# A change to a kernel

A Trainium2 kernel in raw Bass. Each change is traced through the code before it is run; then its result is given, and at the end why.

## The inputs

The reference program's inputs, by name, type and shape:

~~~text
x: float32 [16, 256, 256]
itok_B_0_6: int32 [16]
L0_cond_down_w: float32 [8, 256, 128]
L0_cond_down_b: float32 [8, 128]
L0_cond_up_w: float32 [8, 128, 256]
L0_cond_up_b: float32 [8, 256]
L0_cond_ln_g: float32 [8, 256]
L0_cond_ln_b: float32 [8, 256]
L0_ffn_gate_w: float32 [256, 8]
L0_ffn_gate_b: float32 [8]
L0_ffn_sh_w1: float32 [256, 1024]
L0_ffn_sh_b1: float32 [1024]
L0_ffn_sh_w2: float32 [1024, 256]
L0_ffn_sh_b2: float32 [256]
L0_ffn_ew1: float32 [8, 256, 1024]
L0_ffn_eb1: float32 [8, 1024]
L0_ffn_ew2: float32 [8, 1024, 256]
L0_ffn_eb2: float32 [8, 256]
~~~

## The kernel

This version passes the check below. Parts that the changes do not touch are left out, as marked.

~~~python
import itertools
from contextlib import ExitStack
import concourse.bass as bass
from concourse import mybir
F32 = mybir.dt.float32
F16 = mybir.dt.float16
BF16 = mybir.dt.bfloat16
I32 = mybir.dt.int32
U32 = mybir.dt.uint32
ALU = mybir.AluOpType
ACT = mybir.ActivationFunctionType
AX = mybir.AxisListType
B, S, D = 16, 256, 256
NE, I = 8, 1024
P = 128
NP = B // 2
TS = 256
NF = 2 * B * S // TS
NX = NF - 1 + NE
HS = TS // 2
CAP = B * S + TS
ROWS = NE * CAP + TS
RH = 2 * D + 8
RP = RH + 8
EXPMASK = 0x7F800000
TINY = 1e-30
NOWHERE = 1 << 20
NM = NE + 4
FIRST = -7
NS = 4 * NP
def base(p):
    return 7 * p // 2 + FIRST
def at(s, o):
    return [p for p in range(NP) if s - base(p) == o]
def then(s, o):
    return [p for p in range(NP) if s - base(p) == o + (p < NP - 2) + (p < PT)]
UNITS = [(NE, 0), (NE, 1)] + [(r, m) for r in range(NE) for m in range(2)]
NU = len(UNITS)
EARLY = 4
PT = 2
PACE = 6
MIX = 2 * NF - NX - 1
TILE = list(range(MIX)) + [k for j in range(NX - NF) for k in (NF + j, MIX + j)] + [NF - 1]
LAST = NX - 1
SPREAD = {NP - 2: 49, NP - 1: 56}
READ = MIX - (NX - MIX) - 1
DONE = 23
def blocks(n):
    return 2 if TILE[n] < NF else 1
def cell(k, n):
    return slice(k * NX + TILE[n], k * NX + TILE[n] + 1)
def parts(n):
    if n == LAST:
        return (0, range(6)), (1, range(2)), (0, range(6, 8)), (1, range(2, 8))
    return tuple((j, range(8)) for j in range(blocks(n)))
def upto(n):
    return sum(blocks(k) for k in range(n))
def seen(p, hi):
    return p + 1 + (p > 0 or hi == 4)
def turns(p):
    return 16 * 4 * len(range(p % 3 + (3 if p % 3 < PT else 0), p + 1, 3))
def late(n, c, d):
    return [u for u in range(EARLY, NU) if 4 * n + c - PACE * (u - EARLY) == d]
def adaln_moe(nc, x, xt, ids, wpack, vecs, gnb, gate_w, gate_b, w1, w2, b1, b2, out):
    ctx = ExitStack()
    with ctx:
        def sb(name, shape, dt):
            return ctx.enter_context(nc.sbuf_tensor(name, shape, dt))
        def sem(name):
            return ctx.enter_context(nc.semaphore(name))
        xs_d = nc.dram_tensor("xs_rows", (ROWS, RH // 2), I32, kind="Internal").ap()
        wreg = sb("wreg", [P, NE * 4096], F32)
        hf = sb("hf", [P, 4, 512], F32)
        hh = sb("hh", [P, 2, 4096], F16)
        hl = sb("hl", [P, 2, 4096], F16)
        stage = sb("stage", [P, 2, 2048], F32)
        xT16 = sb("xT16", [P, 3, 2048], F16)
        b2w = sb("b2w", [P, 2, 2, D], F32)
        b2t = sb("b2t", [P, 3, D], F32)
        b2s = sb("b2s", [P, D], F32)
        prm = sb("prm", [P, NE + 1, 16], F32)
        prmr = sb("prmr", [P, NE, 16], F32)
        prme = sb("prme", [P, 3, 16], F32)
        ident = sb("ident", [P, P], F32)
        b1t = sb("b1t", [P, NE + 1, 8], F32)
        mxa = sb("mxa", [P, NM], F32)
        sm = sb("sm", [P, 20], F32)
        xgm = sb("xgm", [P, 6, 2, 4], F32)
        wsel = sb("wsel", [P, 4, 3, 2], F32)
        etab = sb("etab", [1, 5 * NX + 2 * NE], I32)
        we = wreg[:, :].bitcast(F16)
        weu = we.rearrange("p (e m h n) -> p e m h n", e=NE, m=2, h=2)
        wsh = weu[:, NE - 1, :, :, :]
        def carve(first, end, *sizes):
            ends = list(itertools.accumulate(sizes, initial=first))
            assert ends[-1] <= end, (ends[-1], end)
            return [wreg[:, a:a + n] for a, n in zip(ends, sizes)]
        SLOT = [4096 * i for i in range(NE + 1)]
        xT_, wpk_, zT_, st_, mv_, rs_, gnb_t, gw_, gwh_, gb, mxs, mxd, onesf, idt_, ones_, tri_, half, r_kt = carve(
            SLOT[2], SLOT[3], 1536, 1540, 512, 24, 16, 48, 32, 16, 16, NE, NM, NM, P, B, 64, 64, 4, NX)
        ups_, gbs_, Mp_, r_iota, base_, Lg_, MX_, EX_, ix_, MQ_, PQ_, pos_, rw_, mgs = carve(
            SLOT[3], SLOT[4], 768, 2048, 64, NE, 16, 64, 64, 64, 64, 128, 64, 24, 32, 4)
        yb_, k_iota, e_iota, j_iota, ltri_, t0_, t3_, zpad_ = carve(
            SLOT[4], 19360, 2048, NX, NE + 1, 32, 64, 160, 2 * NX, RH)
        xr_, acc_ = carve(19360, SLOT[7], 6 * RP, 6144)
        tg_, ge_ = carve(SLOT[3] + 3412, SLOT[4], NX * NE, 2 * P)
        lw_ = ge_[:, 0:64]
        eq_ = ge_[:, 64:128]
        xT = xT_.rearrange("p (s n) -> p s n", s=3)
        wpk = wpk_[:, 0:1539].rearrange("p (s n) -> p s n", s=3)
        zT = zT_.rearrange("p (s n) -> p s n", s=2)
        st = st_.rearrange("p (i a) -> p i a", a=6)
        mv = mv_.rearrange("p (r i a) -> p r i a", r=2, a=2)
        rs = rs_.rearrange("p (r k i) -> p r k i", r=2, k=6)
        gw = gw_.rearrange("p (k e) -> p k e", k=2)
        gwh = gwh_.bitcast(F16).rearrange("p (k n) -> p k n", k=2)
        idt = idt_[0:1, :].bitcast(I32)
        ups = ups_.rearrange("p (s d) -> p s d", s=3)
        gbs = gbs_.rearrange("p (s q d) -> p s q d", s=4, q=2)
        yb = yb_.rearrange("p (r b n) -> p r b n", r=2, b=2)
        ones, tri = ones_.bitcast(F16), tri_.bitcast(F16)
        Mp = Mp_.bitcast(F16).rearrange("p (r k e) -> p r k e", r=2, e=NE)
        base16 = base_.bitcast(F16)[0:1, 0:32].rearrange("p (i e) -> p i e", e=NE)
        Lg, MX, EX = (a.rearrange("p (r i e) -> p r i e", r=2, e=NE) for a in (Lg_, MX_, EX_))
        ix8 = ix_.bitcast(U32).rearrange("p (r i e) -> p r i e", r=2, e=NE)
        MQ = MQ_.rearrange("p (r i q e) -> p r i q e", r=2, q=2, e=NE)
        PQ = PQ_.rearrange("p (i q e) -> p i q e", q=2, e=NE)
        pos = pos_.bitcast(I32).rearrange("p (r i q) -> p r i q", r=3, q=2)
        rw = rw_.rearrange("p (k i) -> p k i", i=4)
        xr = xr_.bitcast(F16).rearrange("p (r i n) -> p r i n", r=3, n=RP)
        acc = acc_.rearrange("p (r i d) -> p r i d", r=6, d=D)
        zpad = zpad_.bitcast(F16).rearrange("p (j n) -> p j n", j=2)
        ltri = ltri_[0:1, :].rearrange("p (a b) -> p a b", b=NE)
        lw, eq = (a[0:1, :].rearrange("p (a b) -> p a b", b=NE) for a in (lw_, eq_))
        t3 = t3_[0:1, :].rearrange("p (k n) -> p k n", n=NX)
        ge = ge_[0:1, :].rearrange("p (a b) -> p a b", b=32)
        tg = tg_[0:1, :].rearrange("p (a b) -> p a b", b=NE)
        H = [ctx.enter_context(nc.psum_tensor(f"H{i}", [P, 512], F32)) for i in range(4)]
        Y = [ctx.enter_context(nc.psum_tensor(f"Y{i}", [P, 512], F32)) for i in range(2)]
        U = ctx.enter_context(nc.psum_tensor("U", [P, 512], F32))
        Z = ctx.enter_context(nc.psum_tensor("Z", [P, 512], F32))
        XS, XI, XM = sm[:, 0:1], sm[:, 1:2], sm[:, 2:3]
        HI_, TMP, WI, HB = sm[:, 3:4], sm[:, 4:5], sm[:, 5:6], sm[:, 6:7]
        XN, GM, TMP2 = sm[:, 7:8], sm[:, 8:9], sm[:, 9:10]
        small_max = sm[0:NM, 10:11]
        GS, GI, LS = sm[:, 11:12], sm[:, 14:15], sm[:, 15:16]
        M = H[3]
        LG = M[:, 0:64].rearrange("p (i n) -> p i n", i=4)
        RANK = M[:, 64:96].rearrange("p (i e) -> p i e", e=NE)
        COUNT = U[:, 0:NE]
        MX0 = H[2]
        def z_of(b):
            return (H[0] if b == 1 else Z)[:, 0:256]
        def u_of(b):
            return {1: H[1], 3: H[2]}.get(b, U)
        def tn_of(b):
            return Y[b % 2][:, :].rearrange("p (j n) -> p j n", j=2)
        def rows_of(b):
            return xT16[:, b // 2, b % 2 * 1024:b % 2 * 1024 + 1024].rearrange("p (j n) -> p j n", j=2)
        def result(n, j):
            return Y[(n - j) % 2 if n == LAST else n % 2][:, j * D:(j + 1) * D]
        def bound(u):
            return {0: M, 1: Y[1], 3: Z}.get(u, U)[:, 0:P]
        def part(u):
            return sm[:, 16 + u % 2:17 + u % 2]
        def leading(ap):
            return ap.bitcast(BF16)[:, 1::2]
        def scale_of(u):
            return sm[:, 12 + u % 2:13 + u % 2]
        def unit_dst(u):
            rank, m = UNITS[u]
            return wsh[:, m, :, :] if rank == NE else weu[:, rank, m, :, :]
        def xT16_of(p):
            return xT16[:, p % 3, :].rearrange("p (i a t) -> p a i t", i=4, a=4)
        def xTe_of(n):
            return xT16[:, (0, 0, 2)[n % 3], (n % 3 == 1) * 1024:(n % 3 == 1) * 1024 + 1024].rearrange("p (a t) -> p a t", a=4)
# ... lines 177 to 179 left out
        def yo_of(n):
            return (hhw, hlw)[n % 2]
        def acc_of(b):
            return acc[:, b // 2 % 6, 2 * (b % 2):2 * (b % 2) + 2, :]
        def yb_of(b):
            return yb[:, b // 2 % 2, b % 2, :]
        def bc(ap, shape):
            return ap.broadcast_to(shape)
# ... lines 188 to 204 left out
        a_z, a_n, a_xh, a_ex, a_g, a_hh, a_sum, a_high = (sem("a_" + n) for n in ("z", "n", "xh", "ex", "g", "hh", "sum", "high"))
        ae_g, ae_prm, ae_b2 = sem("ae_g"), sem("ae_prm"), sem("ae_b2")
        v_own = sem("v_own")
        v_mxs, v_mxd, v_xs, v_gate, v_const, v_zpad = (sem("v_" + n) for n in ("mxs", "mxd", "xs", "gate", "const", "zpad"))
        v_y, v_rs, v_t, v_xl, v_L, v_M, v_sc, v_pos, v_meta = (sem("v_" + n) for n in ("y", "rs", "t", "xl", "L", "M", "sc", "pos", "meta"))
        v_lo, v_acc, v_scale, v_low, v_ptab, v_etab, v_ord, v_tot = (sem("v_" + n) for n in ("lo", "acc", "scale", "low", "ptab", "etab", "ord", "tot"))
        ve_lo, v_yo, v_sel = (sem("v_" + n) for n in ("elo", "yo", "sel"))
        q_set, q_ident, q_tri, q_iota = (sem("q_" + n) for n in ("set", "ident", "tri", "iota"))
        q_xb, q_xn, q_acc, q_tok, q_b2 = (sem("q_" + n) for n in ("xb", "xn", "acc", "tok", "b2"))
        q_root, v_var, v_first, v_w1 = (sem(n) for n in ("q_root", "v_var", "v_first", "v_w1"))
        out_rows = out.rearrange("b s d -> (b s) d")
        def normed(eng, b):
            if b < 2:
                eng.wait_ge(v_first, b + 1)
            else:
                eng.wait_ge(q_xn, b - 1)
        def scattered(eng):
            for i in range(3):
                eng.wait_ge(d_row[i], 16 * 8 * len(range(i, NP, 3)))
        def stored(eng):
            for i in range(6):
                eng.wait_ge(d_out[i], 32 * len(range(i, NP, 6)))
        def stage_source(w, m, u):
            dst = stage[:, u % 2, :]
            if m == 0:
                return w.rearrange("a (k p) n -> p (a k) n", p=P), dst.rearrange("p (k n) -> p k n", k=2)
            return w.rearrange("a (k p) n -> p (a k) n", p=P), dst.rearrange("p (k n) -> p k n", k=8)
        def sync_program(sp):
            def load_x(b):
                if b >= 12:
                    sp.wait_ge(d_out[b // 2 % 6], 32)
                sp.dma_start(acc_of(b), x[b].rearrange("(j p) d -> p j d", p=P)).then_inc(d_x[b % 12], 16)
            def load_xT(b):
                if b >= 3:
                    sp.wait_ge(p_z, b - 2)
                sp.dma_start(xT[:, b % 3, :], xt[b].rearrange("p k n -> p (k n)")).then_inc(d_xT[b % 3], 16)
            def load_adapter(b):
                if b >= 3:
                    sp.wait_ge(p_up, b - 2)
                    sp.wait_ge(q_xb, b - 2)
                r = sp.value_load(idt[0:1, b:b + 1], min_val=0, max_val=NE - 1)
                sp.dma_start(wpk[:, b % 3, :], wpack[bass.ds(r, 1), :, :].rearrange("a p n -> p (a n)")).then_inc(d_wp[b % 3], 16)
                sp.dma_start(ups[:, b % 3, :], vecs[bass.ds(r, 1), 0:D].broadcast_to([P, D])).then_inc(d_up[b % 3], 16)
            def load_gb(b):
                if b >= 4:
                    normed(sp, b - 4)
                r = sp.value_load(idt[0:1, b:b + 1], min_val=0, max_val=NE - 1)
                sp.dma_start(gbs[:, b % 4, :, :].rearrange("p q d -> p (q d)"), vecs[bass.ds(r, 1), D:3 * D].broadcast_to([P, 2 * D])).then_inc(d_gb[b % 4], 16)
            def turn_rows(p):
                sp.wait_ge(v_xl, p + 1 - PT)
                if 3 <= p < 3 + PT:
                    sp.wait_ge(d_xr[p - 3], 16 * 4)
                if p >= 3:
                    sp.wait_ge(p_h, 8 * (p - 2))
                    sp.wait_ge(p_lg, p - 2)
                for i in range(4):
                    sp.dma_start_transpose(xT16_of(p)[:, :, i, :], xr[:, p % 3, i, 0:2 * D]).then_inc(d_tr[p % 3], 16)
            def rows_back(p):
                sp.wait_ge(v_xt, 2 * p + 2)
                for i in range(4):
                    sp.dma_start_transpose(xr[:, p, i, 0:2 * D].rearrange("p (a t) -> p a t", a=4), xT16[:, p, i * 4 * P:(i + 1) * 4 * P]).then_inc(d_xr[p], 16)
            def load_stage(u):
                rank, m = UNITS[u]
                if u == 2:
                    sp.wait_ge(v_ptab, 1)
                    sp.wait_ge(v_ord, 1)
                sp.wait_ge(v_low, u - 1)
                e = sp.value_load(etab[0:1, 5 * NX + NE + rank:5 * NX + NE + rank + 1], min_val=0, max_val=NE - 1)
                src, dst = stage_source((w1, w2)[m][bass.ds(e, 1), :, :], m, u)
                sp.dma_start(dst, src).then_inc(d_st[u % 2], 16)
            def store_out(b):
                sp.wait_ge(v_acc, b + 1)
                sp.dma_start(out[b].rearrange("(j p) d -> p j d", p=P), acc_of(b)).then_inc(d_out[b // 2 % 6], 16)
            def pad(e):
                r = sp.value_load(etab[0:1, 5 * NX + e:5 * NX + e + 1], min_val=0, max_val=ROWS - TS)
                sp.dma_start(xs_d[bass.ds(r, TS), :].rearrange("(j p) n -> p j n", p=P), zpad[:, :, :].bitcast(I32)).then_inc(d_pad, 16)
            def load_rows(n):
                if n == 0:
# ... lines 283 to 289 left out
                nr = blocks(n) * P
                r = sp.value_load(etab[0:1, cell(1, n)], min_val=0, max_val=ROWS - TS)
                sp.dma_start_transpose(xTe_of(n)[:, :, 0:nr], xs_d[bass.ds(r, nr), 0:D].bitcast(F16)).then_inc(d_xe[n % 3], 16)
                if n >= 6:
                    sp.wait_ge(d_add, 16 * upto(n - 5))
                sp.dma_start(xgm[:, n % 6, 0:blocks(n), :], xs_d[bass.ds(r, nr), D:RH // 2].bitcast(F32).rearrange("(j p) d -> p j d", p=P)).then_inc(d_me[n % 6], 16)
                if n >= 3:
                    sp.wait_ge(q_b2, upto(n - 2) + n - 2)
                e = sp.value_load(etab[0:1, cell(0, n)], min_val=0, max_val=NE - 1)
                sp.dma_start(b2t[:, n % 3, :], b2[bass.ds(e, 1), :].broadcast_to([P, D])).then_inc(d_b2[n % 3], 16)
            sp.dma_start(idt[:, :], ids.rearrange("(a b) -> a b", a=1)).then_inc(d_ids, 16)
            load_xT(0)
# ... lines 302 to 323 left out
            for s in range(NS):
# ... lines 325 to 346 left out
                for p in at(s, 6):
                    if p >= PT:
                        turn_rows(p)
                if s >= 6 and s % 2 == 0:
                    store_out((s - 6) // 2)
                if s == 0:
# ... lines 353 to 366 left out
        def gpsimd_program(pool):
# ... lines 368 to 377 left out
            def xb(b):
                pool.wait_ge(d_up[b % 3], 16 * (b // 3 + 1))
                pool.wait_ge(d_x[b % 12], 16 * (b // 12 + 1))
                if b >= 4:
                    pool.wait_ge(q_acc, b - 3)
                if b >= 4 + 2 * PT:
                    pool.wait_ge(v_xl, b // 2 - 1 - PT)
                    pool.wait_ge(a_xh, b // 2 - 1 - PT)
                elif b >= 4:
                    pool.wait_ge(p_tn, b - b % 2 - 2)
                pool.tensor_tensor(yb_of(b).rearrange("p (j d) -> p j d", j=2), acc_of(b),
                                   bc(ups[:, b % 3, :].unsqueeze(1), [P, 2, D]), ALU.add).then_inc(q_xb, 1)
            def root(p, lo=0, hi=4):
                pool.wait_ge(v_var, seen(p, hi))
                pool.tensor_tensor(rs[:, p % 2, 1, lo:hi], rs[:, p % 2, 0, lo:hi], half[:, lo:hi], ALU.pow).then_inc(q_root, 1)
            def rows(b):
                pool.wait_ge(v_t, b - 1)
                y = yb_of(b).rearrange("p (j d) -> p j d", j=2)
                pool.tensor_tensor(y, y, bc(gbs[:, b % 4, 1:2, :], [P, 2, D]), ALU.add).then_inc(q_xn, 1)
            def residual(b):
                normed(pool, b)
                pool.tensor_tensor(acc_of(b), acc_of(b), yb_of(b).rearrange("p (j d) -> p j d", j=2), ALU.add).then_inc(q_acc, 1)
            def tokens(p):
                if p >= 3:
                    pool.wait_ge(d_row[p % 3], 16 * 8 * (p // 3))
                pool.iota(xr[:, p % 3, :, 2 * D + 6:RH].bitcast(I32), pattern=[[P, 4], [0, 1]], base=512 * p, channel_multiplier=1).then_inc(q_tok, 1)
            def scatter(p, i):
                pool.wait_ge(v_pos, p + 1)
                pool.wait_ge(v_meta, p + 1)
                if p < PT:
                    pool.wait_ge(d_xr[p], 16 * 4)
                else:
                    pool.wait_ge(v_xl, p + 1 - PT)
                pool.wait_ge(q_tok, p + 1)
                if p >= NP - 2:
                    pool.wait_ge(p_h, SPREAD[p] + 3 * i // 2)
                for q in range(2):
                    pool.indirect_dma_start(xs_d, bass.IndirectOffsetOnAxis(pos[:, p % 3, i, q:q + 1], 0), xr[:, p % 3, i, 0:RH].bitcast(I32), None).then_inc(d_row[p % 3], 16)
            xb(0)
            xb(1)
# ... lines 418 to 444 left out
            def weigh_bias(n):
                pool.wait_ge(v_sel, n + 1)
                pool.wait_ge(d_b2[n % 3], 16 * (n // 3 + 1))
                if n >= 2:
                    pool.wait_ge(v_yo, n - 1)
                for j in range(blocks(n)):
                    pool.tensor_scalar(b2w[:, n % 2, j, :], b2t[:, n % 3, :], wsel[:, n % 4, 0, j:j + 1], None, ALU.mult).then_inc(q_b2, 1)
                pool.wait_ge(q_b2, upto(n + 1) + n)
                pool.wait_ge(ae_b2, upto(n + 1))
                w = b2w[:, n % 2, 0:blocks(n), :]
                pool.tensor_tensor(w, w, b2f[:, 0:blocks(n), :], ALU.add).then_inc(q_b2, 1)
            def add_rows(n):
                if n:
                    pool.wait_ge(d_add, 16 * upto(n))
                for j in range(blocks(n)):
                    pool.wait_ge(v_yo, n + 1 + (j if n == LAST else 0))
                    pool.indirect_dma_start(out_rows, bass.IndirectOffsetOnAxis(xgm[:, n % 6, j, 3:4].bitcast(I32), 0), yo_of(n)[:, j, :],
                                            None, bounds_check=B * S - 1, oob_is_err=False, compute_op=ALU.add).then_inc(d_add, 16)
            weigh_bias(0)
# ... lines 464 to 468 left out
        def scalar_program(act):
            def load_shared(m):
                src, dst = stage_source((w1, w2)[m][NE:NE + 1, :, :], m, m)
                act.dma_start(dst, src).then_inc(d_st[m], 16)
            load_shared(0)
            for dst, src in ((gnb_t[:, :], gnb.rearrange("t e (a c) -> (t e a) c", c=32)),
                             (b1t[:, :, :], b1),
                             (gw[:, :, :], gate_w.rearrange("(k p) e -> p k e", p=P)),
                             (gb[:, :], gate_b.rearrange("(a e) -> a e", a=1).broadcast_to([P, NE]))):
                act.dma_start(dst, src, allow_slow_non_contiguous=True).then_inc(d_small, 16)
            for b in range(2):
                act.dma_start(acc_of(b), x[b].rearrange("(j p) d -> p j d", p=P)).then_inc(d_x[b], 16)
            def relu(b):
                act.wait_ge(p_z, b + 1)
                if b >= 2:
                    act.wait_ge(p_up, b - 1)
                act.activation(zT[:, b % 2, :], z_of(b), ACT.Relu, bias=wpk[:, b % 3, 512:513]).then_inc(a_z, 1)
            def norm(p):
                act.wait_ge(v_rs, p)
                r = rs[:, p % 2, :, :]
                for i in range(4):
                    y = yb[:, p % 2, i // 2, i % 2 * D:(i % 2 + 1) * D]
                    act.activation(y, y, ACT.Identity, bias=r[:, 5, i:i + 1], scale=r[:, 4, i:i + 1]).then_inc(a_n, 1)
            def high_turned(b):
                act.wait_ge(p_tn, b + 1)
                act.wait_ge(v_xs, 1)
                act.activation(rows_of(b)[:, :, 0:D], tn_of(b), ACT.Copy, scale=XS).then_inc(a_xt, 1)
            def high_rows(p):
                normed(act, 2 * p + 1)
                act.wait_ge(v_xs, 1)
                if p >= 3:
                    act.wait_ge(d_row[p % 3], 16 * 8 * (p // 3))
                if p >= 3 + PT:
                    act.wait_ge(d_tr[p % 3], turns(p - 3))
                act.activation(xr[:, p % 3, :, 0:D], yb[:, p % 2, :, :].rearrange("p b (j d) -> p (b j) d", j=2), ACT.Copy, scale=XS).then_inc(a_xh, 1)
            def exps(p):
                act.wait_ge(v_sc, p + 1)
                act.activation(EX[:, p % 2, :, :], EX[:, p % 2, :, :], ACT.Exp).then_inc(a_ex, 1)
            def unit_out_free(u):
                rank, m = UNITS[u]
                if m == 0 and rank == 2:
                    act.wait_ge(v_xl, NP - PT)
                    act.wait_ge(q_acc, B)
                    act.wait_ge(p_up, B)
                    act.wait_ge(v_etab, 1)
                    act.wait_ge(d_pad, 16 * (NE + 1))
                    scattered(act)
                if m == 0 and rank == 4:
                    stored(act)
                if m == 0 and rank == NE - 1:
                    act.wait_ge(p_y, B)
            def unit_sums(u):
                unit_out_free(u)
                act.wait_ge(d_st[u % 2], 16 * (u // 2 + 1))
                if u == 2:
                    act.wait_ge(v_ord, 1)
                if u >= 2:
                    act.wait_ge(p_sum, u - 1)
                act.activation(unit_dst(u)[:, 0, :], stage[:, u % 2, :], ACT.Abs, accum_out=part(u)).then_inc(a_sum, 1)
                rank, m = UNITS[u]
                if m == 0 and rank < NE:
                    e = act.value_load(etab[0:1, 5 * NX + NE + rank:5 * NX + NE + rank + 1], min_val=0, max_val=NE - 1)
                    act.activation(prmr[:, rank, :], prm[:, bass.ds(e, 1), :].rearrange("p a n -> p (a n)"), ACT.Copy).then_inc(a_prm, 1)
            def unit_high(u):
                act.wait_ge(a_sum, u + 1)
                if u:
                    act.wait_ge(v_scale, u + 1)
                else:
                    act.wait_ge(v_w1, 1)
                act.activation(unit_dst(u)[:, 0, :], stage[:, u % 2, :], ACT.Copy, scale=scale_of(u)).then_inc(a_high, 1)
            def gelu(t, c):
                g = 8 * t + c
                pr = prm[:, NE, :]
                act.wait_ge(p_h, g + 1)
                act.wait_ge(v_scale, 1)
                if g >= 4:
                    act.wait_ge(v_lo, (g - 4) // 2 + 1)
                act.activation(hf[:, g % 4, :], H[g % 3][:, :], ACT.Gelu_apprx_tanh, bias=pr[:, c:c + 1], scale=pr[:, 8:9]).then_inc(a_g, 1)
            def high_h(t, q):
                pr = prm[:, NE, :]
                g = 8 * t + 2 * q
                act.wait_ge(a_g, g + 2)
                if t >= 2:
                    act.wait_ge(p_y, 2 * (t - 1))
                act.activation(hh[:, t % 2, q * 1024:(q + 1) * 1024], hf[:, g % 4:g % 4 + 2, :].rearrange("p a n -> p (a n)"), ACT.Copy, scale=pr[:, 9:10]).then_inc(a_hh, 1)
            unit_sums(0)
            unit_high(0)
            load_shared(1)
            relu(0)
            relu(1)
            relu(2)
            high_turned(0)
            relu(3)
            high_turned(1)
            unit_sums(1)
            for s in range(NS):
                t, q = s // 4, s % 4
                gelu(t, 2 * q)
                gelu(t, 2 * q + 1)
                high_h(t, q)
                if s == 4:
                    exps(0)
                for p in at(s, 0):
                    relu(2 * p)
                for p in at(s, 1):
                    relu(2 * p + 1)
                for p in at(s, 5):
                    if p >= PT:
                        high_rows(p)
                for p in then(s, 8):
                    if p:
                        exps(p)
                for p in at(s, 4):
                    norm(p)
                if s == 1:
                    unit_high(1)
                    high_turned(2)
                    high_turned(3)
                if s == 27:
                    unit_sums(2)
                if s == 28:
                    unit_sums(3)
                if s == 29:
                    unit_high(2)
                if s == 30:
                    unit_high(3)
            def gelu_tile(n, c):
                pr = prme[:, n % 3, :]
                if c == 0:
                    if n >= 3:
                        act.wait_ge(v_yo, n - 2)
                    r = act.value_load(etab[0:1, cell(4, n)], min_val=0, max_val=NE - 1)
                    act.activation(pr[:, 0:12], prmr[:, bass.ds(r, 1), 0:12].rearrange("p a n -> p (a n)"), ACT.Copy).then_inc(ae_prm, 1)
                    act.wait_ge(ae_prm, n + 1)
                act.wait_ge(pe_h, 4 * n + c + 1)
                if n:
                    act.wait_ge(ve_lo, 4 * (n - 1) + c + 1)
                else:
                    act.wait_ge(v_lo, 4 * NP)
                w = blocks(n) * P
                for half in range(2):
                    ch = 2 * c + half
                    act.activation(hf[:, c, half * w:(half + 1) * w], H[c][:, half * w:(half + 1) * w],
                                   ACT.Gelu_apprx_tanh, bias=pr[:, ch:ch + 1], scale=pr[:, 8:9]).then_inc(ae_g, 1)
            def first_bias(n):
                act.wait_ge(v_sel, n + 1)
                if n:
                    act.wait_ge(q_b2, upto(n) + n)
                else:
                    act.wait_ge(d_b2s, 16)
                for j in range(blocks(n)):
                    act.activation(b2f[:, j, :], b2s[:, :], ACT.Copy, scale=wsel[:, n % 4, 2, j:j + 1]).then_inc(ae_b2, 1)
            for n in range(NX):
                for c in range(4):
                    gelu_tile(n, c)
                    if c == 2:
                        first_bias(n)
                    for u in late(n, c, 5):
                        unit_high(u)
                    for u in late(n, c, 0):
                        unit_sums(u)
        def vector_program(dve):
            own = itertools.count(1)
            def pow2(src, inverse, scale, tmp=TMP):
                dve.tensor_scalar(tmp.bitcast(I32), src.bitcast(I32), EXPMASK, None, ALU.bitwise_and).then_inc(v_own, 1)
                dve.wait_ge(v_own, next(own))
                dve.tensor_scalar(inverse, tmp, TINY, 2.0 ** -14, ALU.max, ALU.mult).then_inc(v_own, 1)
                dve.wait_ge(v_own, next(own))
                return dve.reciprocal(scale, inverse)
            def constants():
                dve.tensor_scalar(base16[:, :, :], bc(k_iota[0:1, 0:NE].unsqueeze(1), [1, 4, NE]), float(CAP), None, ALU.mult).then_inc(v_own, 1)
                next(own)
                dve.tensor_scalar(e_iota[0:1, :], k_iota[0:1, 0:NE + 1], float(CAP), None, ALU.mult).then_inc(v_own, 1)
                next(own)
                dve.tensor_scalar(j_iota[0:1, :], k_iota[0:1, 0:32], float(HS), None, ALU.mult).then_inc(v_own, 1)
                next(own)
                dve.tensor_scalar(r_kt[0:1, 0:NF], k_iota[0:1, 0:NF], float(TS), None, ALU.mult).then_inc(v_own, 1)
                next(own)
                dve.tensor_scalar(r_kt[0:1, NF:NX], k_iota[0:1, 0:NX - NF], float(HS), None, ALU.mult).then_inc(v_own, 1)
                dve.wait_ge(v_own, next(own))
                dve.tensor_tensor(ltri, bc(k_iota[0:1, 0:NE].unsqueeze(2), [1, NE, NE]), bc(k_iota[0:1, 0:NE].unsqueeze(1), [1, NE, NE]),
                                  ALU.is_ge).then_inc(v_const, 1)
            def first_scale():
                dve.wait_ge(p_sum, 1)
                dve.tensor_reduce(GM, bound(0), AX.X, ALU.max).then_inc(v_own, 1)
                dve.wait_ge(v_own, next(own))
                pow2(GM, WI, scale_of(0)).then_inc(v_w1, 1)
            def hidden_scale():
                pr = prm[:, NE, :]
                dve.tensor_scalar(pr[:, 8:9], WI, XI, None, ALU.mult).then_inc(v_own, 1)
                next(own)
                dve.tensor_scalar(HB, GM, XN, pr[:, 12:13], ALU.mult, ALU.add).then_inc(v_own, 1)
                dve.wait_ge(v_own, next(own))
                pow2(HB, HI_, pr[:, 9:10], TMP2).then_inc(v_scale, 1)
                dve.wait_ge(v_scale, 1)
            def unit_low(u):
                dve.wait_ge(a_high, u + 1)
                dve.scalar_tensor_tensor(unit_dst(u)[:, 1, :], stage[:, u % 2, :], scale_of(u), unit_dst(u)[:, 0, :],
                                         ALU.mult, ALU.subtract).then_inc(v_low, 1)
            dve.memset(zpad[:, :, :], 0.0).then_inc(v_own, 1)
            dve.wait_ge(v_own, next(own))
            dve.memset(zpad[:, :, 2 * D + 6:RH].bitcast(I32), NOWHERE).then_inc(v_zpad, 1)
            dve.memset(Mp[:, :, :, :], 0.0).then_inc(v_own, 1)
            next(own)
            dve.memset(mxs[:, NE + 1:NE + 3], 0.0).then_inc(v_own, 1)
            dve.wait_ge(v_own, next(own))
            first_scale()
            dve.wait_ge(d_small, 64)
            dve.tensor_reduce(mxs[:, 0:NE + 1], b1t[:, :, :], AX.X, ALU.max, apply_absolute_value=True).then_inc(v_own, 1)
            next(own)
            dve.tensor_reduce(mxs[:, NE + 3:NE + 4], gw[:, :, :], AX.XY, ALU.max, apply_absolute_value=True).then_inc(v_own, 1)
            next(own)
            dve.tensor_reduce(mxs[0:64, NE + 1:NE + 2], gnb_t[0:64, :], AX.X, ALU.max, apply_absolute_value=True).then_inc(v_own, 1)
            dve.wait_ge(v_own, next(own))
            dve.tensor_reduce(mxs[64:128, NE + 2:NE + 3], gnb_t[64:128, :], AX.X, ALU.max, apply_absolute_value=True).then_inc(v_mxs, 1)
            dve.tensor_copy(prm[:, :, 0:8], b1t[:, :, :]).then_inc(v_own, 1)
            next(own)
            dve.wait_ge(q_iota, 1)
            dve.tensor_copy(k_iota[:, :], t3_[:, 0:NX].bitcast(I32)).then_inc(v_own, 1)
            dve.wait_ge(v_own, next(own))
            dve.tensor_copy(prm[:, :, 11:12], k_iota[:, 0:NE + 1].unsqueeze(2)).then_inc(v_own, 1)
            next(own)
            dve.memset(prm[:, :, 8:11], 1.0).then_inc(v_own, 1)
            next(own)
            dve.memset(prm[:, :, 13:16], 0.0).then_inc(v_own, 1)
            next(own)
            constants()
            dve.wait_ge(p_mxr, 1)
            dve.tensor_reduce(small_max, MX0[0:NM, 0:P], AX.X, ALU.max).then_inc(v_own, 1)
            dve.wait_ge(v_own, next(own))
            dve.tensor_scalar(mxd[0:NM, :], ident[0:NM, 0:NM], small_max, None, ALU.mult).then_inc(v_mxd, 1)
            unit_low(0)
            dve.wait_ge(p_mxb, 1)
            dve.tensor_copy(mxa[:, :], MX0[:, 128:128 + NM]).then_inc(v_own, 1)
            next(own)
            dve.tensor_copy(prm[:, :, 12:13], MX0[:, 128:128 + NE + 1].unsqueeze(2)).then_inc(v_own, 1)
            dve.wait_ge(v_own, next(own))
            dve.tensor_scalar(XM, mxa[:, NE + 1:NE + 2], 16.0, mxa[:, NE + 2:NE + 3], ALU.mult, ALU.add).then_inc(v_own, 1)
            dve.wait_ge(v_own, next(own))
            dve.tensor_scalar(XN, mxa[:, NE + 1:NE + 2], mxa[:, NE + 2:NE + 3], 256.0, ALU.add, ALU.mult).then_inc(v_own, 1)
            dve.wait_ge(v_own, next(own))
            pow2(XM, XI, XS).then_inc(v_xs, 1)
            def gate_halves():
                pow2(mxa[:, NE + 3:NE + 4], GI, GS, TMP2).then_inc(v_own, 1)
                dve.wait_ge(v_own, next(own))
                dve.tensor_scalar(LS, GI, XI, None, ALU.mult).then_inc(v_own, 1)
                next(own)
                dve.tensor_scalar(gwh[:, :, 0:NE], gw[:, :, :], GS, None, ALU.mult).then_inc(v_own, 1)
                dve.wait_ge(v_own, next(own))
                dve.scalar_tensor_tensor(gwh[:, :, NE:2 * NE], gw[:, :, :], GS, gwh[:, :, 0:NE], ALU.mult, ALU.subtract).then_inc(v_gate, 1)
            def unit_scale(u):
                rank, m = UNITS[u]
                pr = prm[:, NE, :] if rank == NE else prmr[:, rank, :]
                dve.wait_ge(p_sum, u + 1)
                if rank < NE:
                    dve.wait_ge(a_prm, rank + 1)
                dve.tensor_reduce(GM, bound(u), AX.X, ALU.max).then_inc(v_own, 1)
                dve.wait_ge(v_own, next(own))
                pow2(GM, WI, scale_of(u)).then_inc(v_own, 1)
                dve.wait_ge(v_own, next(own))
                if m == 0:
                    dve.tensor_scalar(pr[:, 8:9], WI, XI, None, ALU.mult).then_inc(v_own, 1)
                    next(own)
                    dve.tensor_scalar(HB, GM, XN, pr[:, 12:13], ALU.mult, ALU.add).then_inc(v_own, 1)
                    dve.wait_ge(v_own, next(own))
                    pow2(HB, HI_, pr[:, 9:10], TMP2).then_inc(v_scale, 1)
                else:
                    dve.tensor_scalar(pr[:, 10:11], WI, HI_, None, ALU.mult).then_inc(v_scale, 1)
                dve.wait_ge(v_scale, u + 1)
            def statistics(b):
                dve.wait_ge(p_up, b + 1)
                dve.wait_ge(q_xb, b + 1)
                y = yb_of(b)
                dve.tensor_tensor(y, u_of(b)[:, :], y, ALU.add).then_inc(v_y, 1)
                dve.wait_ge(v_y, b + 1)
                for j in range(2):
# ... lines 745 to 751 left out
            def variances(p, n, lo=0, hi=4):
                dve.wait_ge(v_own, n)
                dve.tensor_scalar(rs[:, p % 2, 0, lo:hi], mv[:, p % 2, lo:hi, 1], 1e-5, None, ALU.add).then_inc(v_var, 1)
            def newton(p, lo=0, hi=4):
                r = rs[:, p % 2, :, lo:hi]
                dve.wait_ge(q_root, seen(p, hi))
                dve.scalar_tensor_tensor(r[:, 2, :], r[:, 1, :], -0.5, r[:, 0, :], ALU.mult, ALU.mult).then_inc(v_own, 1)
                dve.wait_ge(v_own, next(own))
                dve.tensor_tensor(r[:, 3, :], r[:, 2, :], r[:, 1, :], ALU.mult).then_inc(v_own, 1)
                dve.wait_ge(v_own, next(own))
                dve.scalar_tensor_tensor(r[:, 4, :], r[:, 3, :], 1.5, r[:, 1, :], ALU.add, ALU.mult).then_inc(v_own, 1)
                dve.wait_ge(v_own, next(own))
            def roots(p):
                newton(p)
                r = rs[:, p % 2, :, :]
                dve.scalar_tensor_tensor(r[:, 5, :], mv[:, p % 2, :, 0], -1.0, r[:, 4, :], ALU.mult, ALU.mult).then_inc(v_rs, 1)
# ... lines 768 to 782 left out
            def low_turned(b):
                dve.wait_ge(a_xt, b + 1)
                xp = rows_of(b)
                dve.scalar_tensor_tensor(xp[:, :, D:2 * D], tn_of(b), XS, xp[:, :, 0:D], ALU.mult, ALU.subtract).then_inc(v_xt, 1)
            def gain(b):
                dve.wait_ge(a_n, 2 * b - 2)
                dve.wait_ge(d_gb[b % 4], 16 * (b // 4 + 1))
                y = yb_of(b).rearrange("p (j d) -> p j d", j=2)
                dve.tensor_tensor(y, y, bc(gbs[:, b % 4, 0:1, :], [P, 2, D]), ALU.mult).then_inc(v_t, 1)
            def low_rows(p):
                dve.wait_ge(a_xh, p + 1 - PT)
                dve.scalar_tensor_tensor(xr[:, p % 3, :, D:2 * D], yb[:, p % 2, :, :].rearrange("p b (j d) -> p (b j) d", j=2), XS,
                                         xr[:, p % 3, :, 0:D], ALU.mult, ALU.subtract).then_inc(v_xl, 1)
            def choose(p):
                r = p % 2
                L = Lg[:, r, :, :]
# ... lines 799 to 823 left out
            def place(p):
                r = p % 2
                dve.wait_ge(p_rank, p + 1)
                dve.tensor_tensor(PQ, MQ[:, r, :, :, :], bc(RANK.unsqueeze(2), [P, 4, 2, NE]), ALU.mult).then_inc(v_own, 1)
                dve.wait_ge(v_own, next(own))
                if p >= 3:
                    dve.wait_ge(d_row[p % 3], 16 * 8 * (p // 3))
                with nc.allow_low_precision("positions"):
                    dve.reduce_sum(pos[:, p % 3, :, :], PQ, AX.X).then_inc(v_pos, 1)
# ... lines 833 to 861 left out
            def order():
# ... lines 863 to 871 left out
                eqd = next(own)
                dve.tensor_tensor(etab[0:1, 5 * NX:5 * NX + NE], cnt, e_iota[0:1, 0:NE], ALU.add).then_inc(v_ptab, 1)
                dve.wait_ge(v_own, eqd)
                dve.tensor_tensor(lw, bc(cnt.unsqueeze(1), sq), bc(cnt.unsqueeze(2), sq), ALU.is_gt).then_inc(v_own, 1)
# ... lines 876 to 885 left out
                dve.wait_ge(v_own, next(own))
                dve.tensor_copy(etab[0:1, 5 * NX + NE:5 * NX + 2 * NE], es).then_inc(v_ord, 1)
            def running(dst, src):
                dve.tensor_tensor(lw, ltri, bc(src.unsqueeze(1), sq), ALU.mult).then_inc(v_own, 1)
                dve.wait_ge(v_own, next(own))
                dve.reduce_sum(dst, lw, AX.X).then_inc(v_own, 1)
                dve.wait_ge(v_own, next(own))
# ... lines 893 to 929 left out
            def tables():
# ... lines 931 to 952 left out
                next(own)
                dve.tensor_scalar(etab[0:1, 4 * NX:5 * NX], t3[:, 0, :], float(NE - 1), None, ALU.min).then_inc(v_own, 1)
                dve.wait_ge(v_own, next(own))
                dve.reduce_sum(t3[:, 1, :], tg, AX.X).then_inc(v_own, 1)
                next(own)
                dve.tensor_scalar(etab[0:1, 2 * NX:3 * NX], t3[:, 0, :], float(NE - 1), 8192.0, ALU.min, ALU.mult).then_inc(v_own, 1)
                dve.wait_ge(v_own, next(own))
                dve.tensor_tensor(t3[:, 1, :], t3[:, 1, :], r_kt[0:1, :], ALU.add).then_inc(v_own, 1)
# ... lines 961 to 966 left out
                next(own)
                dve.tensor_scalar(etab[0:1, 3 * NX:4 * NX], t3[:, 0, :], 4.0, None, ALU.add).then_inc(v_own, 1)
                dve.wait_ge(v_own, next(own))
                sc = [1, NX, NE - 1]
                dve.tensor_tensor(tg[:, :, 0:NE - 1], bc(t3[:, 1, :].unsqueeze(2), sc), bc(e_iota[0:1, 1:NE].unsqueeze(1), sc), ALU.is_ge).then_inc(v_own, 1)
                next(own)
                dve.tensor_copy(etab[0:1, NX:2 * NX], t3[:, 1, :]).then_inc(v_own, 1)
                dve.wait_ge(v_own, next(own))
                with nc.allow_low_precision("expert numbers"):
                    dve.reduce_sum(etab[0:1, 0:NX], tg[:, :, 0:NE - 1], AX.X).then_inc(v_etab, 1)
            def low_h(t, q):
                pr = prm[:, NE, :]
                g = 8 * t + 2 * q
                dve.wait_ge(a_hh, 4 * t + q + 1)
                if t >= 2:
                    dve.wait_ge(p_y, 2 * (t - 1))
                dve.scalar_tensor_tensor(hl[:, t % 2, q * 1024:(q + 1) * 1024], hf[:, g % 4:g % 4 + 2, :].rearrange("p a n -> p (a n)"), pr[:, 9:10],
                                         hh[:, t % 2, q * 1024:(q + 1) * 1024], ALU.mult, ALU.subtract).then_inc(v_lo, 1)
            def shared_rows(b):
                pr = prm[:, NE, :]
                dve.wait_ge(p_y, b + 1)
                dve.wait_ge(q_acc, b + 1)
                a = acc_of(b).rearrange("p j d -> p (j d)")
                dve.scalar_tensor_tensor(a, Y[b % 2][:, :], pr[:, 10:11], a, ALU.mult, ALU.add).then_inc(v_acc, 1)
            first_rows(0)
            first_rows(1)
# ... lines 993 to 998 left out
            for s in range(NS):
# ... lines 1000 to 1007 left out
                if s == 26:
                    order()
                if s >= 6 and s % 2 == 0:
                    shared_rows((s - 6) // 2)
                for p in at(s, 6):
# ... lines 1013 to 1050 left out
            def split_h(n, c):
                pr = prme[:, n % 3, :]
                w = blocks(n) * TS
                dst = slice(c * w, (c + 1) * w)
# ... lines 1055 to 1058 left out
                dve.wait_ge(ae_g, 8 * n + 2 * c + 2)
                dve.tensor_scalar(hh[:, n % 2, dst], hf[:, c, 0:w], pr[:, 9:10], None, ALU.mult).then_inc(v_own, 1)
                dve.wait_ge(v_own, next(own))
                dve.scalar_tensor_tensor(hl[:, n % 2, dst], hf[:, c, 0:w], pr[:, 9:10], hh[:, n % 2, dst],
                                         ALU.mult, ALU.subtract).then_inc(ve_lo, 1)
            def select(n):
                nb = blocks(n)
                pr, w, m = prme[:, n % 3, :], wsel[:, n % 4, :, 0:nb], xgm[:, n % 6, 0:nb, :]
                dve.wait_ge(d_me[n % 6], 16 * (n // 6 + 1))
                dve.wait_ge(ae_prm, n + 1)
                if n >= 4:
                    dve.wait_ge(q_b2, upto(n - 3) + n - 3)
                    dve.wait_ge(v_yo, n - 3)
                dve.tensor_scalar(w[:, 2, :], m[:, :, 2], pr[:, 11:12], None, ALU.is_equal).then_inc(v_own, 1)
                next(own)
                dve.scalar_tensor_tensor(w[:, 0, :], m[:, :, 2], pr[:, 11:12], m[:, :, 0], ALU.is_equal, ALU.mult).then_inc(v_own, 1)
                dve.wait_ge(v_own, next(own))
                dve.tensor_tensor(w[:, 0, :], w[:, 0, :], m[:, :, 1], ALU.add).then_inc(v_sel, 1)
                dve.wait_ge(v_sel, n + 1)
                dve.tensor_scalar(w[:, 1, :], w[:, 0, :], pr[:, 10:11], None, ALU.mult).then_inc(v_own, 1)
                dve.wait_ge(v_own, next(own))
            def evacuate(n):
                dve.wait_ge(q_b2, upto(n + 1) + n + 1)
                if n >= 2:
                    dve.wait_ge(d_add, 16 * upto(n - 1))
                for j in range(blocks(n)):
                    if j == 0 or n == LAST:
                        dve.wait_ge(pe_y, n + 1 + j)
                    t = dve.scalar_tensor_tensor(yo_of(n)[:, j, :], result(n, j), wsel[:, n % 4, 1, j:j + 1],
                                                 b2w[:, n % 2, j, :], ALU.mult, ALU.add)
                    if n == LAST or j == blocks(n) - 1:
                        t.then_inc(v_yo, 1)
            for n in range(NX + 1):
                if n < NX:
                    select(n)
                    if n == LAST:
                        evacuate(n - 1)
                    for c in range(4):
# ... lines 1097 to 1099 left out
                        for u in late(n, c, 4):
                            unit_scale(u)
                        if n == 0 and c == 0:
                            shared_rows(B - 3)
                        if n == 0 and c == 3:
                            shared_rows(B - 2)
                            shared_rows(B - 1)
                if n >= 1 and n != LAST:
                    evacuate(n - 1)
        def tensor_program(pe):
# ... lines 1110 to 1122 left out
            def down(b):
                pe.wait_ge(d_wp[b % 3], 16 * (b // 3 + 1))
                pe.wait_ge(d_xT[b % 3], 16 * (b // 3 + 1))
                if b:
                    pe.wait_ge(a_z, b)
                for k in range(2):
                    t = pe.matmul(z_of(b), wpk[:, b % 3, k * P:(k + 1) * P], xT[:, b % 3, k * 256:(k + 1) * 256],
                                  start=k == 0, stop=k == 1)
                t.then_inc(p_z, 1)
            def up(b):
                pe.wait_ge(a_z, b + 1)
                if b == 3:
                    pe.wait_ge(v_xs, 1)
                elif b >= 2:
                    pe.wait_ge(v_y, b)
                for j in range(2):
                    t = pe.matmul(u_of(b)[:, j * D:(j + 1) * D], zT[:, b % 2, j * P:(j + 1) * P], wpk[:, b % 3, 256:512], start=True, stop=True)
                t.then_inc(p_up, 1)
            def turn(b):
                normed(pe, b)
                if b >= 2:
                    pe.wait_ge(v_xt, b - 1)
                if b == 3:
                    pe.wait_ge(v_scale, 2)
                for k in range(2):
                    for j in range(2):
                        t = pe.matmul(tn_of(b)[:, j, k * P:(k + 1) * P], yb_of(b)[:, j * D + k * P:j * D + (k + 1) * P], ident[:, :], start=True, stop=True)
                t.then_inc(p_tn, 1)
# ... lines 1151 to 1178 left out
            def total():
                pe.wait_ge(v_tot, NP)
                pe.wait_ge(v_y, B)
                pe.matmul(COUNT, ones[:, :], Mp[:, NP % 2, 7, :], start=True, stop=True).then_inc(p_cnt, 1)
            def gemm1(t, c):
                g = 8 * t + c
                if c == 0 and t < PT:
                    pe.wait_ge(v_xt, 2 * t + 2)
                elif c == 0:
# ... lines 1188 to 1199 left out
            def gemm2(t, j):
                pe.wait_ge(v_lo, 4 * t + 4)
                b = 2 * t + j // 2
                if j % 2 == 0 and b >= 2:
                    pe.wait_ge(v_acc, b - 1)
                if t == 0 and j == 0:
                    pe.wait_ge(v_low, 2)
                    pe.wait_ge(v_xt, 3)
                if t == 0 and j == 2:
                    pe.wait_ge(v_xt, 4)
                for c in range(8):
                    for n, (hx, h) in enumerate(((hh, 0), (hh, 1), (hl, 0))):
                        m = pe.matmul(Y[b % 2][:, j % 2 * D:(j % 2 + 1) * D], hx[:, t % 2, c * 512 + j * P:c * 512 + (j + 1) * P],
                                      wsh[:, 1, h, c * D:(c + 1) * D], start=c == 0 and n == 0, stop=c == 7 and n == 2)
                if j % 2:
                    m.then_inc(p_y, 1)
            def warm(n):
                for i in range(n):
                    pe.matmul(H[0][:, :], zpad[:, 0, 0:P], zpad[:, 0, 0:512], start=True, stop=True)
            def read_slot(n):
                return pe.value_load(etab[0:1, cell(2, n)], min_val=0, max_val=8192 * (NE - 1))
            pe.wait_ge(v_zpad, 1)
            warm(14)
# ... lines 1223 to 1276 left out
            def expert_gemm1(n, e):
                pe.wait_ge(d_xe[n % 3], 16 * (n // 3 + 1))
                xp = xTe_of(n)
                for c in range(4):
# ... lines 1281 to 1285 left out
                    for half in range(2):
                        col = (2 * c + half) * P
                        for i, (k, h, a) in enumerate((k, h, a) for k in range(2) for h, a in ((0, 0), (0, 2), (1, 0))):
                            m = pe.matmul(H[c][:, half * w:(half + 1) * w], we[:, bass.ds(e + h * 2048 + k * 1024 + col, P)],
                                          xp[:, a + k, 0:w], start=i == 0, stop=i == 5)
                    m.then_inc(pe_h, 1)
                    if c == 1 and n + 1 < MIX:
                        slots[n + 1] = read_slot(n + 1)
                    for u in late(n, c, 4):
                        unit_bound(u)
            def expert_gemm2(n, e):
                if n < LAST - 1:
                    pe.wait_ge(ve_lo, 4 * n + 4)
                if n >= 2:
                    pe.wait_ge(v_yo, n - 1)
                else:
                    pe.wait_ge(v_acc, B - 1 + n)
                w = blocks(n) * P
                k = n - READ + MIX
                for j, chunks in parts(n):
                    if j and MIX <= k < NX:
                        slots[k] = read_slot(k)
                    for c in chunks:
                        if n >= LAST - 1 and j == 0 and c % 2 == 0:
                            pe.wait_ge(ve_lo, 4 * n + c // 2 + 1)
                        if n == LAST and j == 1 and c == 0:
                            pe.wait_ge(v_yo, n)
                        for i, (hx, h) in enumerate(((hh, 0), (hh, 1), (hl, 0))):
                            m = pe.matmul(result(n, j), hx[:, n % 2, c * w + j * P:c * w + (j + 1) * P],
                                          we[:, bass.ds(e + 4096 + h * 2048 + c * D, D)], start=c == 0 and i == 0, stop=c == 7 and i == 2)
                    if c == 7 and (n == LAST or j == blocks(n) - 1):
                        m.then_inc(pe_y, 1)
            for n in range(NX + 1):
                if n < NX:
# ... lines 1320 to 1323 left out
                    elif n == DONE:
                        pe.wait_ge(v_low, NU)
                    if n == LAST:
                        expert_gemm2(n - 1, slots[n - 1])
                    expert_gemm1(n, slots[n])
                if n + 1 < DONE:
                    ready = pe.value_load(etab[0:1, cell(3, n + 1)], min_val=4, max_val=2 * NE + 2)
                if n == 0:
                    for j in range(4):
                        gemm2(NP - 1, j)
                elif n != LAST:
                    expert_gemm2(n - 1, slots[n - 1])
        block = ctx.enter_context(nc.Block())
# ... lines 1337 to 1341 left out
def kernel(**inputs):
# ... lines 1343 to 1363 left out
    for name, a in lay.items():
        arrays[f"in_{name}"] = np.ascontiguousarray(a)
        args.append(nc.dram_tensor(f"in_{name}", a.shape, mybir.dt.from_np(a.dtype), kind="ExternalInput").ap())
    args.append(nc.dram_tensor("out_y", (B, S, D), F32, kind="ExternalOutput").ap())
# ... lines 1368 to 1371 left out
~~~

## The check

Each version is built for the chip and then run in the instruction-level simulator with its race detector on. The run must end, and the outputs must be finite and agree with the reference within bounds. A version can fail by a data race, a semaphore race, a deadlock, NaN or inf, wrong values, a read of memory that it has not written, or a refusal by the build. The simulator fills memory that was never written with NaN and refuses most reads of bytes that still belong to an earlier tile. The race detector takes semaphore waits and drains, with what follows from them, as order. Queue order serves between TensorE's matmuls and transposes, except in the row-tile case below; on another engine it does not order a compute instruction's write after an earlier compute instruction's read, whatever the distance. It also counts as data races, when nothing orders them, two engines on one PSUM bank and 32-partition quadrant, reads included; two matmuls from different row tiles of one tiling mode into one bank and quadrant; and two Pool instructions in which different Q7 cores both read or both write the same 16 partitions, the cores being counted from each operand's start partition. A wait on an engine's compute instruction covers its earlier compute instructions. Most reads of SBUF or PSUM bytes last written under another tensor's name are refused, padding included.

## Change 1, to the kernel above

~~~diff
--- before.py
+++ after.py
@@ -51,7 +51,7 @@
     return slice(k * NX + TILE[n], k * NX + TILE[n] + 1)
 def parts(n):
     if n == LAST:
-        return (0, range(6)), (1, range(2)), (0, range(6, 8)), (1, range(2, 8))
+        return (0, range(6)), (1, range(3)), (0, range(6, 8)), (1, range(3, 8))
     return tuple((j, range(8)) for j in range(blocks(n)))
 def upto(n):
     return sum(blocks(k) for k in range(n))
@@ -619,9 +619,11 @@
                 for j in range(blocks(n)):
                     act.activation(b2f[:, j, :], b2s[:, :], ACT.Copy, scale=wsel[:, n % 4, 2, j:j + 1]).then_inc(ae_b2, 1)
             for n in range(NX):
+                if n == LAST:
+                    first_bias(n)
                 for c in range(4):
                     gelu_tile(n, c)
-                    if c == 2:
+                    if c == 2 and n < LAST:
                         first_bias(n)
                     for u in late(n, c, 5):
                         unit_high(u)
~~~

### Trace

1. The diff by hunk.
 - `parts`: at `n == LAST` the j=1 prefix grows from `range(2)` to `range(3)` and its tail shrinks to `range(3, 8)`. It touches PE issue order in `expert_gemm2`, the Y banks, `hh`/`hl`, `pe_y` and `ve_lo`.
 - `scalar_program`: `first_bias(LAST)` moves from after `gelu_tile(LAST, 2)` to before `gelu_tile(LAST, 0)`. It touches `b2f`, `b2s`, `wsel`, and the semaphores `v_sel`, `q_b2`, `ae_b2`, `ae_prm`.

2. Numbers. NF = 2·16·256/256 = 32, NX = 32−1+8 = 39, LAST = 38, MIX = 64−39−1 = 24. `TILE` is 0..23, then seven pairs (32+j, 24+j), then 31, giving 24+14+1 = 39 entries. TILE[38] = 31 and TILE[37] = 30, so both tiles have two blocks. TILE[36] = 38, so that tile has one.

3. Hunk 1, coverage: does every chunk still run once per block? Block 0 has 0..5 then 6,7; block 1 has 0..2 then 3..7. Each covers 0..7 once. `start=c == 0 and i == 0` and `stop=c == 7 and i == 2` still fire once per block. Closed.

4. Hunk 1, operands: does chunk 2 of block 1 read `hh`/`hl` before they are split? Block 0 runs first and waits `ve_lo` at c = 0, 2, 4 for 4·38+1, +2, +3, that is 153, 154, 155. `ve_lo` of 155 covers the three pairs, chunks 0..5, and both token blocks lie within each chunk's width w = 256. Chunk 2 is in the second pair, already waited at 154. Chunks 3..7 come after block 0's c = 6 wait for 156. Closed.

5. Hunk 1, banks: `result(38, 0)` is Y[0] and `result(38, 1)` is Y[(38−1)%2] = Y[1], so the interleaved groups lie in different banks. A start flag clears bits only within its own bank, as the Trainium skill's PSUM page states, so neither group clears the other's. Y[1] held tile 37's result; `if n == LAST and j == 1 and c == 0: pe.wait_ge(v_yo, n)` waits for 38, which `evacuate(37)` gives. `select(38)` and that `evacuate(37)` precede `split_h` on DVE.

6. Hunk 1, `pe_y`: the increment needs c == 7 at the end of a part. The parts end with c = 5, 2, 7, 7, so it fires at the third part (39) and fourth part (40), as `pe_wait` in `evacuate`, `n + 1 + j`, expects. Closed; hunk 1 changes only the interleave.

7. Hunk 2, bias input: `first_bias(38)` waits `q_b2` at upto(38)+38, which is `weigh_bias(37)`'s final add; that needs `ae_b2` of upto(38), supplied by `first_bias(37)` at its usual place in trip 37. So this wait, and with it the reuse of `b2f`, does not depend on the moved position.

8. Hunk 2, `v_sel`: the first line is `act.wait_ge(v_sel, n + 1)`, that is 39. The printed increment is the final `w[:, 0, :]` add in `select`, one per call, so 39 is reached only by `select(38)`. What does `select(38)` wait for? It waits `d_me`, then `dve.wait_ge(ae_prm, n + 1)`, that is `ae_prm >= 39`.

9. Who raises `ae_prm`? Only `gelu_tile`, when c == 0: the copy into `prme` with `.then_inc(ae_prm, 1)`, once per tile. First trip: after `gelu_tile(0, 0)` it is 1, and `select(0)` wants 1. Middle trip n = 20: it becomes 21 before `first_bias(20)` after c = 2, and `select(20)` wants 21. Before trip 38 it is 38.

10. On trip 38 ACT now issues `first_bias(38)` first and stops at `v_sel >= 39`. `gelu_tile(38, 0)`, whose copy would make `ae_prm` 39, lies behind that wait in the same ACT stream. DVE stops in `select(38)` at `ae_prm >= 39` and never makes `v_sel` 39. Could another stream raise either? `scalar_program` is printed whole and holds the only write to `prme`; another raise of `ae_prm` would break the counts of step 9 in the kernel that passes. So the cycle is ACT → DVE → ACT, on every schedule.

11. What else stops? `evacuate(37)` comes after `select(38)` on DVE, so `v_yo` of 38 never arrives and PE stalls too; `weigh_bias(38)` waits `v_sel` of 39 on Pool.

12. Weighing. Hunk 1 is sound by steps 3 to 6. Hunk 2 puts a wait on `select(38)` ahead of the `ae_prm` increment that `select(38)` itself needs. No data fault is seen earlier, since trips 0 to 37 of ACT are unchanged. The forecast is a hang at the last expert tile, certain rather than possible.

Verdict before the run: it deadlocks (chance of passing: 2 in 100).

### Result

The version deadlocked.

~~~text
DeadlockException: Deadlock detected!
simulate(): machine quiescent with 5 timeline(s) still parked — deadlock:
  Core 0: DVE waits for ACT, ACT waits for DVE.
  Core 0: DVE is stuck at I-8574 (EventSemaphore, just before kernel.py:1074): ae_prm (Sem184) is 38 and must be >= 39. ACT I-5954 (Activation, kernel.py:601) would add 1, but comes 7 instructions after I-5935, where ACT is stuck.
  Core 0: ACT is stuck at I-5935 (EventSemaphore, just before kernel.py:620): v_sel (Sem212) is 38 and must be >= 39. DVE I-8578 (TensorTensor, kernel.py:1078) would add 1, but comes 3 instructions after I-8574, where DVE is stuck.
  Core 0: PE is stuck at I-28296 (FusedRegOps, just before kernel.py:1316): v_elo (Sem210) is 152 and must be >= 153. DVE I-8591 (TensorScalarPtr, kernel.py:1064) would add 1, but comes 11 instructions after I-8574, where DVE is stuck; 3 more instructions would add to it.
  Core 0: PL is stuck at I-3741 (EventSemaphore, just before kernel.py:451): v_sel (Sem212) is 38 and must be >= 39. DVE I-8578 (TensorTensor, kernel.py:1078) would add 1, but comes 3 instructions after I-8574, where DVE is stuck.
  Core 0: SP is stuck at I-25946 (UnconditionalBranch, just after kernel.py:299): d_add (Sem103) is 1072 and must be >= 1136. PL I-3751 (DMACopy, kernel.py:461) would add 16, but comes 7 instructions after I-3741, where PL is stuck; 3 more instructions would add to it.
~~~

## Trying a fix

Step 10 found it: ACT parks at `v_sel` 38 of 39, DVE at `ae_prm` 38 of 39. The repair must raise `ae_prm` before ACT waits; calling `first_bias(LAST)` right after that copy still precedes the last tile's first Gelu, whereas waiting until after `gelu_tile(LAST, 0)` would not.

~~~diff
--- before.py
+++ after.py
@@ -601,4 +601,6 @@
                     act.activation(pr[:, 0:12], prmr[:, bass.ds(r, 1), 0:12].rearrange("p a n -> p (a n)"), ACT.Copy).then_inc(ae_prm, 1)
                     act.wait_ge(ae_prm, n + 1)
+                    if n == LAST:
+                        first_bias(n)
                 act.wait_ge(pe_h, 4 * n + c + 1)
                 if n:
@@ -620,6 +622,4 @@
                     act.activation(b2f[:, j, :], b2s[:, :], ACT.Copy, scale=wsel[:, n % 4, 2, j:j + 1]).then_inc(ae_b2, 1)
             for n in range(NX):
-                if n == LAST:
-                    first_bias(n)
                 for c in range(4):
                     gelu_tile(n, c)
~~~

The copy now raises `ae_prm` to 39, so `select(38)` can raise `v_sel` to 39 without any Gelu of tile 38. The other wait, `q_b2` at upto(38)+38, needs `weigh_bias(37)`, fed by `first_bias(37)`, and guards the reuse of `b2f`. The remaining risk is a fault that the hang hid, in the interleave of `parts` or in what `b2f` overlays; steps 3 to 6 make the former small. Chance of passing: 91 in 100.

The patched version passed the check.

The run confirms that the early `first_bias(38)` works once the `prme` copy and its `ae_prm` increment come first; the patched version was not run on a chip. The patch cures the cycle and adds no order beyond that. It gives up only the place before the whole of `gelu_tile(38, 0)`: the bias now follows that call's `v_yo` wait and copy, still ahead of its Gelus. The `parts` hunk was never run alone. What `b2f` overlays is set in left-out lines, so that its bytes are free at the earlier place rests on the run, not on the printed code.

## Why change 1 failed

An engine cannot pass a wait whose increment depends on its own later instruction. The rule follows from the code, since ACT issues its stream in order, and from the message. Before the change `first_bias(38)` followed `gelu_tile(38, 2)`, so the copy had already been issued. A chip would hang too: the Trainium skill's page on debugging hangs names unsatisfiable semaphore waits as a cause.

The trace in hindsight. The forecast was right. Steps 8 to 10 decided it.

Step 11 is false in its link "so `v_yo` of 38 never arrives and PE stalls too". PE stops earlier, at `ve_lo` 152 needing 153, the first wait of block 0 in `expert_gemm2(38)`; the `v_yo` wait for 38 comes only with block 1. Step 11 also left out SP, parked on `d_add` 1072 needing 1136.

Step 6 cites "`pe_wait` in `evacuate`"; the line is `dve.wait_ge(pe_y, n + 1 + j)`.

Step 10's doubt about another raiser of `ae_prm` is settled by the message, which names the ACT copy as the increment that would come. Steps 3 to 6 fit the patched version, which keeps the `range(3)` interleave and passes.

To carry over. When a block with a semaphore wait is moved earlier on one engine, follow the awaited increment back through the waits ahead of it on its own engine, and from those through any further engine, and check that none can be met only by an increment the first engine now issues after the moved block.
